# A change to a kernel

A Trainium2 kernel in raw Bass. Each change is traced through the code before it is run; then its result is given, and at the end why.

## The inputs

From the reference program:

~~~python
kernel_name = 'mk_decoder_postln_d2_seqx_r4_600ef4'
~~~

The reference program's inputs, by name, type and shape:

~~~text
x: float32 [2, 1024, 256]
ctx_1024: float32 [2, 77, 256]
mask_Bx1xSxS2_ik0: int32 [2, 1, 1024, 77]
L0_attn_norm_w: float32 [4, 256]
L0_attn_norm_b: float32 [4, 256]
L0_attn_in_proj_w: float32 [4, 256, 1024]
L0_attn_conv_w: float32 [4, 512, 4]
L0_attn_conv_b: float32 [4, 512]
L0_attn_xproj_w: float32 [4, 512, 96]
L0_attn_dtproj_w: float32 [4, 64, 512]
L0_attn_dtproj_b: float32 [4, 512]
L0_attn_A_log: float32 [4, 512, 16]
L0_attn_skip_D: float32 [4, 512]
L0_attn_out_proj_w: float32 [4, 512, 256]
L0_attn_fn_w: float32 [256]
L0_attn_fn_b: float32 [256]
L0_xattn_Wq: float32 [256, 256]
L0_xattn_bq: float32 [256]
L0_xattn_Wk1: float32 [256, 256]
L0_xattn_bk1: float32 [256]
L0_xattn_Wk2: float32 [256, 256]
L0_xattn_bk2: float32 [256]
L0_xattn_Wv1: float32 [256, 256]
L0_xattn_bv1: float32 [256]
L0_xattn_Wv2: float32 [256, 256]
L0_xattn_bv2: float32 [256]
L0_xattn_Wo: float32 [256, 256]
L0_xattn_bo: float32 [256]
L0_xattn_g0: float32 [256]
L0_xattn_beta0: float32 [256]
L0_xattn_g1: float32 [256]
L0_xattn_beta1: float32 [256]
L0_ffn_ln1_scale: float32 [256]
L0_ffn_ln1_shift: float32 [256]
L0_ffn_wq: float32 [256, 256]
L0_ffn_wk: float32 [256, 256]
L0_ffn_wv: float32 [256, 256]
L0_ffn_wo: float32 [256, 256]
L0_ffn_bo: float32 [256]
L0_ffn_ln2_scale: float32 [256]
L0_ffn_ln2_shift: float32 [256]
L0_ffn_gate_w: float32 [256, 8]
L0_ffn_w1: float32 [8, 256, 512]
L0_ffn_w2: float32 [8, 256, 512]
L0_ffn_w3: float32 [8, 512, 256]
L1_attn_Wk: float32 [256, 256]
L1_attn_bk: float32 [256]
L1_attn_Wv: float32 [256, 1024]
L1_attn_bv: float32 [1024]
L1_attn_Wf: float32 [1024, 256]
L1_attn_bf: float32 [256]
L1_xattn_W_Q: float32 [256, 256]
L1_xattn_W_K: float32 [256, 256]
L1_xattn_W_V: float32 [256, 256]
L1_xattn_W_O: float32 [256, 256]
L1_ffn_w_in: float32 [1024, 256]
L1_ffn_w_out: float32 [256, 512]
L1_ffn_w1: float32 [1024, 256]
L1_ffn_w2: float32 [8, 256, 512]
L1_ffn_wg: float32 [2, 256]
L1_ffn_we: float32 [8, 256]
L1_ffn_gb: float32 [2]
L1_ffn_eb: float32 [8]
~~~

## The kernel

This version passes the check below. Parts that the changes do not touch are left out, as marked.

~~~python
from contextlib import ExitStack
import concourse.bass as bass
from concourse import mybir
F32 = mybir.dt.float32
BF16 = mybir.dt.bfloat16
I32 = mybir.dt.int32
FR = mybir.dt.float32r
ALU = mybir.AluOpType
ACT = mybir.ActivationFunctionType
AX_X = mybir.AxisListType.X
P = 128
D = 256
DC = D // P
B = 2
S = 1024
TOK = B * S
NT = TOK // P
BT = S // P
BANK = 512
# ... lines 20 to 22 left out
class Shared:
    def __init__(self, nc, ctx, ins, out):
        self.nc, self.ctx, self.ins, self.out = nc, ctx, ins, out
        self.arena = ctx.enter_context(nc.sbuf_tensor("base", [P, BASE], F32))
        self.psum = ctx.enter_context(nc.psum_tensor("psum", [P, 8, BANK], F32))
# ... lines 28 to 43 left out
    def take(self, pattern, count, **sizes):
        view = self.arena[:, self.top:self.top + count]
        assert view.shape[1] == count, (self.top, count)
        self.top += count
        return view.rearrange(pattern, **sizes) if pattern else view
# ... lines 49 to 64 left out
    def sem(self, name):
        handle = self.nc.alloc_semaphore(name=f"phase{self.phase}_{name}")
        self.phase_sems.append(handle)
        return handle
# ... lines 69 to 75 left out
        eng.affine_select(out=sh.ident, in_=sh.ident, compare_op=ALU.not_equal, fill=1.0, base=0,
                          pattern=[[-1, P]], channel_multiplier=1).then_inc(sh.const_ready, 2)
        eng.affine_select(out=sh.ident_bf, in_=sh.ident_bf, compare_op=ALU.not_equal, fill=1.0, base=0,
                          pattern=[[-1, P]], channel_multiplier=1).then_inc(sh.const_ready, 2)
    return {"pool": pool}
class Norm:
    def __init__(self, sh, name, tiles):
        self.sh = sh
# ... lines 84 to 91 left out
    def stats_tile(self, eng, src, t):
        eng.bn_stats(self.bn[:, t, :], src).then_inc(self.stats, 1)
    def aggregate(self, eng, rep=0):
# ... lines 95 to 101 left out
    def vector(self, eng, src, dst, rep=0, wait_std=True):
# ... lines 103 to 107 left out
    def normalize(self, eng, src, dst, rep=0):
# ... lines 109 to 115 left out
    def scalar(self, eng, rep=0):
# ... lines 117 to 122 left out
class GroupNorm:
    GT = 4
    N = NT // GT
    def __init__(self, sh, name):
        self.sh, self.name = sh, name
# ... lines 128 to 132 left out
        self.made = sh.sem(name + "_made")
        self.stats, self.rooted, self.shifted, self.normed = [], [], [], []
    def use(self):
        run = len(self.stats)
        for kind, sems in (("stats", self.stats), ("rooted", self.rooted), ("shifted", self.shifted), ("normed", self.normed)):
# ... lines 138 to 155 left out
        eng.activation(rstd, rstd, ACT.Exp, scale=-0.5).then_inc(self.rooted[run], 1)
# ... lines 157 to 159 left out
        eng.scalar_tensor_tensor(out=self.shift[:, at], in0=self.mv[:, at, 0], scalar=-1.0, in1=self.rstd[:, at],
                                 op0=ALU.mult, op1=ALU.mult).then_inc(self.shifted[run], 1)
# ... lines 162 to 170 left out
        self.sh = sh
        self.turned, self.taken = sh.sem("turned"), sh.sem("turn_taken")
# ... lines 173 to 185 left out
    def scalar(self, eng, dst, run, scale=None, bias=None):
# ... lines 187 to 204 left out
    eng.matmul(dst, a[0], b[0], start=first, stop=False)
    eng.matmul(dst, a[0], b[1], start=False, stop=False)
    return eng.matmul(dst, a[1], b[0], start=False, stop=last)
def mamba(sh):
    nc, ins, ps = sh.nc, sh.ins, sh.psum
    NB, E, NS, R, KC = 4, 512, 16, 64, 4
# ... lines 211 to 242 left out
    x_rows = sh.take(None, BANK)
# ... lines 244 to 279 left out
    GT, OUT = 19, 23
# ... lines 281 to 310 left out
    def tile_of(f, t):
# ... lines 312 to 325 left out
    order = [k for p in range(HALF) for k in ([] if on_pool(p) else [p]) + ([p - LATE] if p >= LATE and on_pool(p - LATE) else [])]
# ... lines 327 to 331 left out
    def sync(eng):
# ... lines 333 to 338 left out
        def load(i):
            for dst, src in (
                (w_in, ins["L0_attn_in_proj_w"][i].rearrange("(c p) n -> p c n", p=P)),
                (w_x, ins["L0_attn_xproj_w"][i].rearrange("(m p) n -> p m n", p=P)),
                (w_dt[0:R, :], ins["L0_attn_dtproj_w"][i]),
                (cw, ins["L0_attn_conv_w"][i].rearrange("(m p) k -> p m k", p=P)),
                (cb, ins["L0_attn_conv_b"][i].rearrange("(m p) -> p m", p=P)),
                (dtb, ins["L0_attn_dtproj_b"][i].rearrange("(m p) -> p m", p=P)),
                (skip, ins["L0_attn_skip_D"][i].rearrange("(m p) -> p m", p=P)),
                (a_log, ins["L0_attn_A_log"][i].rearrange("(m p) n -> p m n", p=P)),
            ):
                eng.dma_start(dst, src, allow_slow_non_contiguous=True).then_inc(w_loaded, 16)
# ... lines 351 to 476 left out
    def scalar(eng):
# ... lines 478 to 513 left out
        def step(f, m):
# ... lines 515 to 831 left out
    sh.done = (x_done, 1)
    sh.top = mark
    return {"sync": sync, "pool": pool, "scalar": scalar, "vector": vector, "tensor": tensor}
def mamba_out(sh):
    ins, ps = sh.ins, sh.psum
# ... lines 837 to 840 left out
    added = sh.sem("fn_added")
    gn = GroupNorm(sh, "fn")
    run1, run2 = gn.use(), gn.use()
    before = sh.done
    Q = gn.N
    wide = [P, gn.GT, D]
# ... lines 847 to 857 left out
    def pool(eng):
# ... lines 859 to 861 left out
        for q in range(Q):
            rows = x0[:, q * gn.GT:(q + 1) * gn.GT, :]
            eng.tensor_tensor(rows, rows, fb.unsqueeze(1).to_broadcast(wide), ALU.add).then_inc(based, 1)
# ... lines 865 to 874 left out
    def vector(eng):
        eng.wait_ge(*before)
        def affine(q):
            gn.wait_normed(eng, q, run1)
            eng.wait_ge(loaded, 48)
            eng.tensor_tensor(group(q), group(q), fw.unsqueeze(1).to_broadcast(wide), ALU.mult).then_inc(scaled, 1)
# ... lines 881 to 883 left out
            eng.tensor_tensor(sh.x[:, at, :], group(q), x0[:, at, :], ALU.add).then_inc(added, 1)
            eng.wait_ge(added, q + 1)
# ... lines 886 to 895 left out
    sh.done = (gn.normed[run2], NT)
    sh.top = mark
# ... lines 898 to 902 left out
PARTS = 3
# ... lines 904 to 907 left out
class Masks:
    def __init__(self, sh):
        self.sh = sh
        self.mask_q = sh.take(None, P // 2).bitcast(BF16)
        self.made = sh.sem("masks_made")
        self.ready = (self.made, 2)
    def pool(self, eng):
        made = self.made
        eng.memset(self.mask_q, 0.0).then_inc(made, 1)
        eng.wait_ge(made, 1)
        eng.affine_select(out=self.mask_q, in_=self.mask_q, compare_op=ALU.is_ge, fill=-1e30,
                          base=0, pattern=[[-1, P]], channel_multiplier=1).then_inc(made, 1)
def causal_attention(sh, name, dv, scale, v_load, out_tok, staged, sent):
    ps, nc = sh.psum, sh.nc
# ... lines 922 to 926 left out
    SLOTS = 3
# ... lines 928 to 940 left out
    stacked = [sh.sem(f"{name}_stacked{r}") for r in range(SLOTS)]
# ... lines 942 to 951 left out
    cut = [u for u in range(U2) if units2[u][1][0][1] >= 4 * units2[u][0]]
# ... lines 953 to 955 left out
    LAG = 2
    EARLY = U2 * 6 // 8
# ... lines 958 to 963 left out
    def sync(eng, scratch, stacks_wait, v_wait):
        def load_stacks(i):
            for side, (dst, which) in enumerate(((qs, Q_PARTS), (ks, K_PARTS))):
                for blk, part in enumerate(which):
                    src = scratch[side, part, i].rearrange("(h d) s -> d h s", h=G)
                    eng.dma_start(dst[i % SLOTS][blk * DH:(blk + 1) * DH], src).then_inc(stacked[i % SLOTS], 16)
# ... lines 970 to 992 left out
    def pool(eng, start):
        for wait in start:
            eng.wait_ge(*wait)
# ... lines 996 to 1003 left out
    def masks(eng):
        for slot in sent:
            eng.wait_ge(*slot)
        eng.memset(ks[SLOTS - 1][STACK:STACK + PARTS], -1.0).then_inc(s["init"], 1)
        eng.wait_ge(s["init"], 6)
        for i in range(GROUPS):
            for u in cut:
                eng.wait_ge(s["exped"], i * (2 * U2) + 2 * u + 2)
                corner = ex[:, u % RE, :, 0:P]
                eng.affine_select(out=corner, in_=corner, compare_op=ALU.is_ge, fill=0.0, base=0,
                                  pattern=[[0, 2], [1, P]], channel_multiplier=-1).then_inc(s["masked"], 1)
# ... lines 1015 to 1046 left out
    def vector(eng):
# ... lines 1048 to 1054 left out
        def max_parts(i):
# ... lines 1056 to 1060 left out
            eng.tensor_tensor(mr[:, 0], mx[:, 0], mp[:, :, :, 0], ALU.subtract).then_inc(s["max_done"], 1)
# ... lines 1062 to 1064 left out
            eng.tensor_tensor(mp[:, :, :, 2], mr[:, 0], mp[:, :, :, 1], ALU.subtract).then_inc(s["max_done"], 1)
        def output(i, o):
            n = i * OUTS + o
            eng.wait_ge(s["turned"], n + 1)
# ... lines 1069 to 1074 left out
            for t in range(4):
                eng.tensor_tensor(dst(t), src[:, t, :, 0:dv], rc[:, o % 2, t, 0:heads].unsqueeze(2)
                                  .to_broadcast([P, heads, dv]), ALU.mult).then_inc(s["scaled"], 1)
# ... lines 1078 to 1081 left out
        for i in range(GROUPS):
            lo = 0
            for o in range(OUTS):
                if i + 1 < GROUPS:
                    hi = min((last_of[o] + LAG + 3) * U1 // EARLY, U1)
# ... lines 1087 to 1091 left out
    def tensor(eng):
        def score(i, u):
# ... lines 1094 to 1097 left out
            if u == 0:
                eng.wait_ge(stacked[i % SLOTS], (i // SLOTS + 1) * (16 * STACK_DMAS))
# ... lines 1100 to 1115 left out
        def products(i, u, between):
            first_unit = u - 1 if packed else u
            qc, _, o = units2[u]
            if u in cut:
                eng.wait_ge(s["masked"], i * len(cut) + cut.index(u) + 1)
# ... lines 1121 to 1135 left out
        def turn_output(i, o):
# ... lines 1137 to 1140 left out
            mm.then_inc(s["turned"], 1)
# ... lines 1142 to 1144 left out
        for i in range(GROUPS):
# ... lines 1146 to 1150 left out
            for u, (qc, blocks, o) in enumerate(units2):
# ... lines 1152 to 1154 left out
                hi = min((u + 1) * U1 // EARLY, U1) if more else 0
# ... lines 1156 to 1187 left out
def write_parts(sh, name, tasks, scratch, weights, hT, start):
    ps = sh.psum
    st = sh.take("p (r s) -> p r s", 2 * S, r=2)
    rest = sh.take("p (r s) -> p r s", 2 * S, r=2)
    SLOTS = 4
    part = [sh.take(None, SLOTS * S // 2).bitcast(BF16).rearrange("p (r s) -> p r s", r=SLOTS) for _ in range(PARTS)]
    s = {k: sh.sem(f"{name}_{k}") for k in ("projected", "taken", "part0", "rest", "part1", "part2")}
    sent = [sh.sem(f"{name}_sent{r}") for r in range(SLOTS)]
# ... lines 1196 to 1205 left out
    def scalar(eng):
        proj = 0
        for n, (side, m, b, w, bias) in enumerate(tasks):
            if n >= 2:
                eng.wait_ge(s["rest"], n - 1)
            if n >= SLOTS:
                eng.wait_ge(sent[n % SLOTS], (n // SLOTS) * 48)
# ... lines 1213 to 1223 left out
            eng.activation(part[0][:, n % SLOTS, :], st[:, n % 2, :], ACT.Copy).then_inc(s["part0"], 1)
    def vector(eng):
        for n in range(N):
# ... lines 1227 to 1229 left out
            if n >= SLOTS:
                eng.wait_ge(sent[n % SLOTS], (n // SLOTS) * 48)
            eng.tensor_tensor(rest[:, n % 2, :], st[:, n % 2, :], part[0][:, n % SLOTS, :], ALU.subtract)\
                .then_inc(s["rest"], 1)
            eng.wait_ge(s["rest"], n + 1)
            eng.tensor_copy(part[1][:, n % SLOTS, :], rest[:, n % 2, :]).then_inc(s["part1"], 1)
    def pool(eng):
        for n in range(N):
            eng.wait_ge(s["part1"], n + 1)
            if n >= SLOTS:
                eng.wait_ge(sent[n % SLOTS], (n // SLOTS) * 48)
            eng.tensor_tensor(part[2][:, n % SLOTS, :], rest[:, n % 2, :], part[1][:, n % SLOTS, :], ALU.subtract)\
                .then_inc(s["part2"], 1)
    def sync(eng):
        for n, (side, m, b, w, bias) in enumerate(tasks):
            eng.wait_ge(s["part2"], n + 1)
            for j in range(PARTS):
                dst = scratch[side, j, b * NG + 2 * m:b * NG + 2 * m + 2].rearrange("g r s -> (g r) s")
                eng.dma_start(dst, part[j][:, n % SLOTS, :]).then_inc(sent[n % SLOTS], 16)
    n_proj = sum(t[3] is not None for t in tasks)
    return (st, rest), [(sem, 48 * (N // SLOTS)) for sem in sent], {"taken": s["taken"], "sync": sync, "scalar": scalar, "vector": vector, "pool": pool, "tensor": tensor}
def self_attention(sh):
    ins, nm, tn, ps = sh.ins, sh.norm, sh.turn, sh.psum
    before = sh.done
# ... lines 1254 to 1264 left out
    o_done, x_done = sh.sem("f0_o_done"), sh.sem("f0_x_done")
    run, trun, trun2 = nm.use(), tn.use(), tn.use()
# ... lines 1267 to 1275 left out
    def sync(eng):
# ... lines 1277 to 1285 left out
        def stacks_wait(eng):
            for slot in sent:
                eng.wait_ge(*slot)
# ... lines 1289 to 1296 left out
        tn.scalar(eng, hT, trun, scale=ls, bias=lb)
# ... lines 1298 to 1300 left out
    def vector(eng):
# ... lines 1302 to 1313 left out
        for j in range(NT // 2):
            eng.wait_ge(o_done, j + 1)
# ... lines 1316 to 1318 left out
    def tensor(eng):
        eng.wait_ge(*before)
        tn.tensor(eng, lambda t, c: xn[:, t, c * P:(c + 1) * P], trun, lambda e, t: e.wait_ge(nm.normed, run * NT + t + 1))
# ... lines 1322 to 1339 left out
        for t in range(NT):
# ... lines 1341 to 1344 left out
            if t % 2:
                mm.then_inc(o_done, 1)
    wp_taken = wp["taken"]
    sh.done = (x_done, NT // 2)
    sh.top = mark
    return {"sync": sync, "pool": pool, "scalar": scalar, "vector": vector, "tensor": tensor}
EXPERTS, HID = 8, 512
HC = HID // P
CH = TOK // BANK
class TopTwo:
    def __init__(self, sh, name, n):
        self.n = n
        self.order = sh.take(None, n)
        self.a = sh.take("p (t e) -> p t e", NT * n, t=NT)
        self.low = sh.take(None, NT)
        self.step = sh.sem(name + "_step")
        self.steps = 0
    def did(self, ins):
        self.steps += 1
        ins.then_inc(self.step, 1)
    def wait(self, eng):
        eng.wait_ge(self.step, self.steps)
    def start(self, eng):
        for e in range(self.n):
            self.did(eng.memset(self.order[:, e:e + 1], float(self.n - e)))
        self.wait(eng)
    def pick(self, eng, values, best, one):
        wide = [P, NT, self.n]
        self.did(eng.tensor_reduce(best, values, AX_X, ALU.max))
        self.wait(eng)
        self.did(eng.tensor_tensor(self.a, values, best.unsqueeze(2).to_broadcast(wide), ALU.is_equal))
        self.wait(eng)
        self.did(eng.tensor_tensor(self.a, self.a, self.order.unsqueeze(1).to_broadcast(wide), ALU.mult))
        self.wait(eng)
        self.did(eng.tensor_reduce(self.low, self.a, AX_X, ALU.max))
        self.wait(eng)
        self.did(eng.tensor_tensor(one, self.a, self.low.unsqueeze(2).to_broadcast(wide), ALU.is_equal))
        self.wait(eng)
class Places:
    def __init__(self, sh, name, rows, tiles):
        self.sh, self.rows, self.tiles = sh, rows, tiles
        self.halves = tiles * rows // P
# ... lines 1387 to 1394 stand in the diff
        self.both = sh.take("p (t e) -> p t e", n, t=NT)
        self.totals = sh.take("p (e t) -> p e t", n, e=EXPERTS)
        self.up_to = sh.take("p (e t) -> p e t", n, e=EXPERTS)
        self.first = sh.take("p (e t) -> p e t", n, e=EXPERTS)
        self.pos = sh.take("p (t e) -> p t e", n, t=NT)
        self.chosen = sh.take("p (c t e) -> p c t e", 2 * n, c=2, t=NT)
        self.over = sh.take("p (e j) -> p e j", EXPERTS * EXPERTS, e=EXPERTS)
        self.used, self.ends, self.starts = (sh.take(None, EXPERTS) for _ in range(3))
        self.past = sh.take("p (j e) -> p j e", tiles * EXPERTS, j=tiles)
# ... lines 1404 to 1448 stand in the diff
        self.did(eng.tensor_tensor_scan(self.up_to.rearrange("p e t -> p (e t)"), self.reset.rearrange("p e t -> p (e t)"),
                                        self.totals.rearrange("p e t -> p (e t)"), 0.0, ALU.mult, ALU.add))
        self.wait(eng)
        square = [P, EXPERTS, EXPERTS]
        self.did(eng.scalar_tensor_tensor(self.over, self.count[:, 0:EXPERTS].unsqueeze(1).to_broadcast(square), float(self.rows),
                                          self.up_to[:, :, NT - 1:NT].to_broadcast(square), ALU.mult, ALU.is_lt))
        self.did(eng.tensor_tensor(self.first, self.up_to, self.totals, ALU.subtract))
        self.wait(eng)
        self.did(eng.tensor_reduce(self.used, self.over, AX_X, ALU.add))
        self.wait(eng)
        self.did(eng.tensor_tensor_scan(self.ends, self.ones, self.used, 0.0, ALU.mult, ALU.add))
        self.wait(eng)
        spans = [P, self.tiles, EXPERTS]
        self.did(eng.tensor_tensor(self.past, self.count[:, 0:self.tiles].unsqueeze(2).to_broadcast(spans),
                                   self.ends.unsqueeze(1).to_broadcast(spans), ALU.is_ge))
        self.did(eng.tensor_tensor(self.starts, self.ends, self.used, ALU.subtract))
        self.wait(eng)
        self.did(eng.tensor_reduce(self.owner, self.past, AX_X, ALU.add))
        self.did(eng.scalar_tensor_tensor(self.first, self.starts.unsqueeze(2).to_broadcast([P, EXPERTS, NT]), float(self.rows),
                                          self.first, ALU.mult, ALU.add))
        self.wait(eng)
        self.did(eng.tensor_scalar(self.owner_i, self.owner, float(EXPERTS - 1), None, ALU.min))
        assert self.steps == self.OWNERS
        self.did(eng.tensor_tensor(self.pos, rank.rearrange("p (t e) -> p t e", t=NT),
                                   self.first.rearrange("p e t -> p t e"), ALU.add))
        self.wait(eng)
        for c, one in enumerate((one1, one2)):
            self.did(eng.tensor_tensor(self.chosen[:, c], one, self.pos, ALU.mult))
        self.wait(eng)
        self.did(eng.tensor_reduce(self.place.rearrange("p c t -> p (c t)"),
# ... lines 1479 to 1486 stand in the diff
        self.wait(eng)
        self.did(eng.tensor_scalar(self.hi, self.hi, 12582912.0, None, ALU.subtract))
# ... lines 1489 to 1518 stand in the diff
    mark = sh.top
# ... lines 1520 to 1526 stand in the diff
    w_ring = sh.take("p (r n) -> p r n", WR * WN, r=WR)
    w12 = w_ring[:, :, 0:2 * DC * HID].rearrange("p r (w c n) -> p r w c n", w=2, c=DC)
    w3 = w_ring[:, :, 2 * DC * HID:].rearrange("p r (c n) -> p r c n", c=HC)
    xg = sh.take("p (r d) -> p r d", GR * D, r=GR)
    hx = sh.take("p (r c s) -> p r c s", 2 * DC * ROWS, r=2, c=DC)
# ... lines 1532 to 1538 stand in the diff
    one1 = sh.take("p (t e) -> p t e", NT * EXPERTS, t=NT)
    one2 = sh.take("p (t e) -> p t e", NT * EXPERTS, t=NT)
    best, prob = sh.take("p (k t) -> p k t", 2 * NT, k=2), sh.take("p (k t) -> p k t", 2 * NT, k=2)
# ... lines 1542 to 1558 stand in the diff
        eng.dma_start(ls, feature_columns(ins["L0_ffn_ln2_scale"]), allow_slow_non_contiguous=True).then_inc(s["loaded"], 16)
        eng.dma_start(lb, feature_columns(ins["L0_ffn_ln2_shift"]), allow_slow_non_contiguous=True).then_inc(s["loaded"], 16)
        eng.dma_start(acc.rearrange("p t d -> p (t d)"), sh.x_before).then_inc(acc_in, 16)
        rows = x_rows.rearrange("(t p) d -> p t d", p=P)
        for t in range(0, NT, 4):
            eng.wait_ge(nm.normed, run * NT + t + 4)
            eng.dma_start(rows[:, t:t + 4], xn[:, t:t + 4, :]).then_inc(x_sent, 16)
        def load(j):
            owner = eng.value_load(pl.owner_i[0:1, j:j + 1], min_val=0, max_val=EXPERTS - 1)
            r = j % WR
            for k in range(2):
                eng.dma_start(w12[:, r, k], ins[("L0_ffn_w1", "L0_ffn_w2")[k]][bass.ds(owner, 1)]
                              .rearrange("o (c p) n -> p (o c) n", p=P)).then_inc(w_in[r], 16)
            eng.dma_start(w3[:, r], ins["L0_ffn_w3"][bass.ds(owner, 1)].rearrange("o (c p) n -> p (o c) n", p=P))\
                .then_inc(w_in[r], 16)
# ... lines 1574 to 1601 stand in the diff
        tn.scalar(eng, hT, trun, scale=ls, bias=lb)
        eng.wait_ge(top.step, ratio_at)
        eng.activation(prob[:, 1], prob[:, 1], ACT.Exp).then_inc(s["ratio"], 1)
        def take(j):
            eng.wait_ge(s["turned"], j + 1)
            if j >= 2:
                eng.wait_ge(s["ab_done"], 2 * j - 2)
            for c in range(DC):
                eng.activation(hx[:, j % 2, c], ps[:, j % 2, c * ROWS:(c + 1) * ROWS], ACT.Identity,
                               bias=lb[:, c:c + 1], scale=ls[:, c:c + 1]).then_inc(s["taken"], 1)
# ... lines 1612 to 1617 left out
        for j in range(TILES):
            half(2 * j)
            if j + 1 < TILES:
                take(j + 1)
            half(2 * j + 1)
        nm.scalar(eng, run2)
    def vector(eng):
        eng.wait_ge(*before)
        nm.vector(eng, lambda t: sh.x[:, t, :], lambda t: xn[:, t, :], run)
# ... lines 1627 to 1629 left out
        top.wait(eng)
        top.pick(eng, gate, best[:, 0], one1)
        top.did(eng.scalar_tensor_tensor(gate, one1, -1e30, gate, ALU.mult, ALU.add))
        top.wait(eng)
        top.pick(eng, gate, best[:, 1], one2)
        pl.vector_counts(eng, one1, one2)
# ... lines 1636 to 1647 stand in the diff
        top.did(eng.reciprocal(prob[:, 0], prob[:, 0]))
# ... lines 1649 to 1654 stand in the diff
                eng.wait_ge(s["o_done"], v // 2 - 1)
            j, h = v // 2, v % 2
            eng.tensor_tensor(hid[:, j % 2, 2 * h:2 * h + 2].rearrange("p m s -> p (m s)"), silu[:, v % 2],
                              ps[:, 3 + 2 * (v % 2), :], ALU.mult).then_inc(s["hid_made"], 1)
# ... lines 1659 to 1686 stand in the diff
        eng.wait_ge(*before)
        tn.tensor(eng, lambda t, c: xn[:, t, c * P:(c + 1) * P], trun, lambda e, t: e.wait_ge(nm.normed, run * NT + t + 1))
        eng.wait_ge(s["loaded"], 48)
        eng.wait_ge(tn.taken, 8 * trun + 8)
# ... lines 1691 to 1695 left out
        pl.tensor_ranks(eng, rank, total)
        pl.tensor_list(eng, index)
        def turn(j):
            if j < 2:
                eng.wait_ge(pl.step, pl.INDEX)
            else:
                eng.wait_ge(s["taken"], DC * (j - 1))
            for u in range(DC):
                h = DC * j + u
                eng.wait_ge(g_in[h % GR], 16 * (h // GR + 1))
                for c in range(DC):
                    tr = eng.transpose(ps[:, j % 2, c * ROWS + u * P:c * ROWS + (u + 1) * P],
                                       xg[:, h % GR, c * P:(c + 1) * P], sh.ident)
            tr.then_inc(s["turned"], 1)
        def ab(v):
            j, h, r = v // 2, v % 2, v // 2 % WR
            if h == 0:
                eng.wait_ge(s["taken"], DC * (j + 1))
                eng.wait_ge(w_in[r], 48 * (j // WR + 1))
            if v >= 2:
                eng.wait_ge(s["hid_made"], v - 1)
            for m in range(2 * h, 2 * h + 2):
                for w in range(2):
                    for k in range(DC):
                        mm = eng.matmul(ps[:, 2 + 2 * (v % 2) + w, (m % 2) * ROWS:(m % 2 + 1) * ROWS],
                                        w12[:, r, w, k, m * P:(m + 1) * P], hx[:, j % 2, k], start=k == 0, stop=k == DC - 1)
            mm.then_inc(s["ab_done"], 1)
        def out(j):
# ... lines 1724 to 1730 stand in the diff
                                    start=m == 0, stop=m == HC - 1)
            mm.then_inc(s["o_done"], 1)
        turn(0)
        for j in range(TILES):
# ... lines 1735 to 1740 stand in the diff
        out(TILES - 1)
    sh.done = (nm.normed, run2 * NT + NT)
    sh.top = mark
    return {"sync": sync, "pool": pool, "scalar": scalar, "vector": vector, "tensor": tensor}
CK = 77
class Context:
    HC8 = P // DH
    def __init__(self, sh):
        self.sh = sh
# ... lines 1750 to 1752 left out
        self.s = {k: sh.sem("ctx_" + k) for k in ("loaded", "turned", "ready", "heads")}
        self.ready = (self.s["ready"], 1)
    def stage(self):
        s, sh = self.s, self.sh
# ... lines 1757 to 1759 left out
        def pool(eng):
# ... lines 1761 to 1763 left out
            eng.affine_select(out=self.of_head, in_=self.of_head, compare_op=ALU.is_ge, fill=0.0, base=0,
                              pattern=[[-DH, self.HC8]], channel_multiplier=1).then_inc(s["heads"], 1)
            eng.wait_ge(s["heads"], 2)
            eng.affine_select(out=self.of_head, in_=self.of_head, compare_op=ALU.is_ge, fill=0.0, base=DH - 1,
                              pattern=[[DH, self.HC8]], channel_multiplier=-1).then_inc(s["heads"], 1)
        def tensor(eng):
# ... lines 1770 to 1776 left out
            mm.then_inc(s["turned"], 1)
        def scalar(eng):
            eng.wait_ge(s["turned"], 1)
            eng.activation(self.rows.rearrange("p c s -> p (c s)"), sh.psum[:, 0, 0:DC * B * CK], ACT.Copy).then_inc(s["ready"], 1)
        self.before = sh.done
        sh.done = self.ready
        return {"sync": sync, "pool": pool, "tensor": tensor, "scalar": scalar}
def query_softmax_attention(sh):
    ins, tn, ps, cx = sh.ins, sh.turn, sh.psum, sh.context
    before = sh.done
    mark = sh.top
    hT = sh.take("p (c s) -> p c s", DC * TOK, c=DC)
# ... lines 1789 to 1805 left out
    base = sh.take("p (t d) -> p t d", NT * D, t=NT)
    gn = GroupNorm(sh, "qn")
    Q = gn.N
    wide = [P, gn.GT, D]
# ... lines 1810 to 1827 left out
    def pool(eng):
# ... lines 1829 to 1832 left out
        eng.affine_select(out=own, in_=own, compare_op=ALU.is_ge, fill=0.0, base=0,
                          pattern=[[P, KT], [-CK, H8], [0, DH]], channel_multiplier=1).then_inc(s["own"], 1)
        eng.wait_ge(s["own"], 2)
        eng.affine_select(out=own, in_=own, compare_op=ALU.is_ge, fill=0.0, base=CK - 1,
                          pattern=[[-P, KT], [CK, H8], [0, DH]], channel_multiplier=-1).then_inc(s["own"], 1)
# ... lines 1838 to 1889 left out
    def vector(eng):
        steps = [0]
        def did(ins_):
            steps[0] += 1
            ins_.then_inc(s["step"], 1)
            eng.wait_ge(s["step"], steps[0])
        eng.wait_ge(cx.s["heads"], 3)
        for n in range(4):
            j, m = n // 2, n % 2
            for b in range(B):
                eng.wait_ge(s["moved"], 2 * n + b + 1)
                eng.tensor_tensor(kh[:, j, m, b], kf[:, j, m, b],
                                  cx.of_head.unsqueeze(2).to_broadcast([P, H8, CK]), ALU.mult).then_inc(s["k_ready"], 1)
# ... lines 1903 to 1940 left out
        def first_affine(n):
            gn.wait_normed(eng, n, runs[0])
            rows_o = o[:, group(n), :]
            eng.tensor_tensor(rows_o, rows_o, affine["g0"].unsqueeze(1).to_broadcast(wide), ALU.mult).then_inc(s["scaled"], 1)
            eng.wait_ge(s["scaled"], n + 1)
            eng.tensor_tensor(rows_o, rows_o, affine["beta0"].unsqueeze(1).to_broadcast(wide), ALU.add).then_inc(s["affine"], 1)
# ... lines 1947 to 1962 left out
        def second_affine(n):
            gn.wait_normed(eng, n, runs[1])
            rows_o = o[:, group(n), :]
            eng.tensor_tensor(rows_o, rows_o, affine["g1"].unsqueeze(1).to_broadcast(wide), ALU.mult).then_inc(s["scaled"], 1)
            eng.wait_ge(s["scaled"], Q + n + 1)
            eng.wait_ge(s["based"], n + 1)
            eng.tensor_tensor(rows_o, rows_o, base[:, group(n), :], ALU.add).then_inc(s["affine"], 1)
# ... lines 1970 to 2057 left out
    sh.done = (gn.normed[runs[2]], NT)
    sh.top = mark
    return {"sync": sync, "pool": pool, "scalar": scalar, "vector": vector, "tensor": tensor}
def masked_cross_attention(sh):
    ins, nm, tn, ps, cx = sh.ins, sh.norm, sh.turn, sh.psum, sh.context
    before = sh.done
# ... lines 2064 to 2087 left out
    run, t1, t2 = nm.use(), tn.use(), tn.use()
# ... lines 2089 to 2093 left out
    def pool(eng):
# ... lines 2095 to 2097 left out
        eng.affine_select(out=own, in_=own, compare_op=ALU.is_ge, fill=0.0, base=0,
                          pattern=[[P, KT], [-CK, H8], [0, DH]], channel_multiplier=1).then_inc(s["own"], 1)
        eng.wait_ge(s["own"], 2)
        eng.affine_select(out=own, in_=own, compare_op=ALU.is_ge, fill=0.0, base=CK - 1,
                          pattern=[[-P, KT], [CK, H8], [0, DH]], channel_multiplier=-1).then_inc(s["own"], 1)
# ... lines 2103 to 2113 left out
    def scalar(eng):
# ... lines 2115 to 2126 left out
        def take_turned(t, half):
            sh.wait_apart(eng, s["turned"], t * 2 + half + 1)
# ... lines 2129 to 2145 left out
    def vector(eng):
# ... lines 2147 to 2149 left out
        eng.tensor_scalar(mask, mask, 0.0, -1e30, ALU.is_equal, ALU.mult).then_inc(s["mask_ready"], 1)
# ... lines 2151 to 2153 left out
        for m in range(DC):
            eng.wait_ge(s["moved"], m + 1)
            for b in range(B):
                shape = [P, 8, CK]
                eng.tensor_tensor(kh[:, b, m], kT[:, m, b * CK:(b + 1) * CK].unsqueeze(1).to_broadcast(shape),
                                  cx.of_head.unsqueeze(2).to_broadcast(shape), ALU.mult).then_inc(s["k_ready"], 1)
# ... lines 2160 to 2167 left out
        def scores(t, r):
            sh.wait_apart(eng, s["s_done"], t + 1)
            quarters = [P, 4, 4, CK]
            eng.tensor_tensor(sc[:, r].rearrange("p (a h) k -> p a h k", a=4),
                              ps[:, 0:4, 0:4 * CK].rearrange("p a (h k) -> p a h k", h=4),
                              mask[:, bass.ds(t, 1), :].unsqueeze(1).to_broadcast(quarters), ALU.add).then_inc(s["masked"], 1)
# ... lines 2174 to 2183 left out
        def body(t, r, more):
# ... lines 2185 to 2192 left out
            eng.tensor_tensor(o[:, bass.ds(t, 1), :].rearrange("p o (h n) -> p (o h) n", h=HEADS), src[:, :, 0:DH],
                              rc[:, r].unsqueeze(2).to_broadcast([P, HEADS, DH]), ALU.mult).then_inc(s["scaled"], 1)
        tiles(eng, body)
        for j in range(NT // 2):
            eng.wait_ge(s["o_done"], j + 1)
# ... lines 2198 to 2201 left out
    def tensor(eng):
# ... lines 2203 to 2238 left out
        def turn(t, r, half):
# ... lines 2240 to 2246 left out
            mm.then_inc(s["turned"], 1)
# ... lines 2248 to 2277 left out
        for t in range(NT):
# ... lines 2279 to 2281 left out
            if t % 2:
                mm.then_inc(s["o_done"], 1)
    sh.done = (nm.normed, run * NT + NT)
    sh.top = mark
    return {"sync": sync, "pool": pool, "scalar": scalar, "vector": vector, "tensor": tensor}
def gelu_attention(sh):
    ins, nm, tn, ps = sh.ins, sh.norm, sh.turn, sh.psum
    before = sh.done
# ... lines 2290 to 2314 left out
    o_turned, o_done, x_done, gelu_done = (sh.sem("l1_" + k) for k in ("o_turned", "o_done", "x_done", "gelu_done"))
    run, trun = nm.use(), tn.use()
# ... lines 2317 to 2327 left out
    sh.top = inner
# ... lines 2329 to 2378 left out
        for sem in v_sent:
# ... lines 2380 to 2425 left out
    sh.done = (nm.normed, run * NT + NT)
    sh.top = mark
    return {"sync": sync, "pool": pool, "scalar": scalar, "vector": vector, "tensor": tensor}
def routed_ffn(sh):
    ins, nm, tn, ps = sh.ins, sh.norm, sh.turn, sh.psum
    before = sh.done
# ... lines 2432 to 2438 left out
    w3 = sh.take_parts("p (r c n) -> p r c n", 2 * HC * D, r=2, c=HC)
# ... lines 2440 to 2464 left out
    run, trun = nm.use(), tn.use()
    wide = [P, NT, EXPERTS]
# ... lines 2467 to 2570 left out
                eng.tensor_tensor(sh.x[:, n, :], sh.x[:, n, :], out(c, t), ALU.add).then_inc(s["added"], 1)
# ... lines 2572 to 2653 left out
    sh.done = (nm.normed, run * NT + NT)
    sh.top = mark
# ... lines 2656 to 2660 left out
    sh.masks = Masks(sh)
    return {"pool": sh.masks.pool}
def context_rows(sh):
    sh.context = Context(sh)
# ... lines 2665 to 2667 left out
    normed, last = sh.done
# ... lines 2669 to 2706 left out
        sh = Shared(nc, ctx, ins, out)
# ... lines 2708 to 2743 left out
~~~

## The check

Each version is built for the chip and then run in the instruction-level simulator with its race detector on. The run must end, and the outputs must be finite and agree with the reference within bounds. A version can fail by a data race, a semaphore race, a deadlock, NaN or inf, wrong values, a read of memory that it has not written, or a refusal by the build. The simulator fills memory that was never written with NaN and refuses most reads of bytes that still belong to an earlier tile.

## Change 1, to the kernel above

~~~diff
--- before.py
+++ after.py
@@ -1387,8 +1387,8 @@
         n = NT * EXPERTS
         self.count = sh.take(None, P)
         self.count_i = sh.take(None, P).bitcast(I32)
-        self.line = sh.take(None, 2 * NT)
-        self.line_i = sh.take(None, 2 * NT).bitcast(I32)
+        self.line = sh.take(None, 1)
+        self.line_i = sh.take(None, 2 + 2 * NT).bitcast(I32)
         self.before = sh.take(None, P)
         self.reset = sh.take("p (e t) -> p e t", n, e=EXPERTS)
         self.ones = sh.take(None, EXPERTS)
@@ -1404,45 +1404,61 @@
         self.owner = sh.take(None, tiles)
         self.owner_i = sh.take(None, tiles).bitcast(I32)
         self.place = sh.take("p (c t) -> p c t", 2 * NT, c=2)
-        self.place_i = sh.take("p (c t) -> p c t", 2 * NT, c=2).bitcast(I32)
         self.hi = sh.take(None, 2 * NT)
         self.lo = sh.take(None, 2 * NT)
-        self.slot = sh.take("p (a l) -> p a l", 2 * NT * P, a=2 * NT)
-        self.token = sh.take("p (a j) -> p a j", 2 * NT * self.halves, a=2 * NT)
-        self.index_i = sh.take(None, self.halves).bitcast(I32)
+        na, nh = 2 * NT, self.halves
+        self.slot = sh.take(None, na * P // 2).bitcast(BF16).rearrange("p (a l) -> p a l", a=na)
+        self.inside = sh.take(None, na * nh // 2).bitcast(BF16).rearrange("p (a j) -> p a j", a=na)
+        self.token = sh.take(None, na * nh).bitcast(BF16).rearrange("p (a k j) -> p a k j", a=na, k=2)
+        self.share = sh.take(None, 3 * na * nh // 2).bitcast(BF16).rearrange("p (a k j) -> p a k j", a=na, k=3)
+        self.part = sh.take(None, 3 * na // 2).bitcast(BF16).rearrange("p (k a) -> p k a", k=3)
+        self.rest = sh.take("p (k a) -> p k a", 2 * na, k=2)
+        self.tile_of = sh.take(None, na)
+        self.spare = sh.take(None, 1)
+        self.found = sh.take("p (k j) -> p k j", 2 * nh, k=2)
+        self.empty = sh.take(None, nh)
+        self.weight3 = sh.take("p (k j) -> p k j", 3 * nh, k=3)
+        self.weight = sh.take(None, nh)
+        self.index_i = sh.take(None, nh).bitcast(I32)
+        self.target_i = sh.take(None, nh).bitcast(I32)
         self.made, self.ranked, self.listed = (sh.sem(f"{name}_{k}") for k in ("counts_made", "ranked", "listed"))
+        self.shared = sh.sem(name + "_shared")
         self.step = sh.sem(name + "_place_step")
         self.steps = 0
     def pool(self, eng):
         made = self.made
         eng.iota(self.count_i, [[1, P]], base=0, channel_multiplier=0).then_inc(made, 1)
+        eng.iota(self.line_i[:, 0:1], [[1, 1]], base=1, channel_multiplier=1).then_inc(made, 1)
         for c in range(2):
-            eng.iota(self.line_i[:, c * NT:(c + 1) * NT], [[P, NT]], base=0, channel_multiplier=1).then_inc(made, 1)
+            eng.iota(self.line_i[:, 2 + c * NT:2 + (c + 1) * NT], [[1, NT]], base=0, channel_multiplier=0).then_inc(made, 1)
         eng.memset(self.before, 1.0).then_inc(made, 1)
         eng.memset(self.reset, 1.0).then_inc(made, 1)
         eng.memset(self.ones, 1.0).then_inc(made, 1)
-        eng.wait_ge(made, 6)
+        eng.wait_ge(made, 7)
         eng.affine_select(out=self.before, in_=self.before, compare_op=ALU.is_ge, fill=0.0, base=-1,
                           pattern=[[1, P]], channel_multiplier=-1).then_inc(made, 1)
         eng.memset(self.reset[:, :, 0:1], 0.0).then_inc(made, 1)
         eng.tensor_copy(self.count, self.count_i).then_inc(made, 1)
-        eng.tensor_copy(self.line, self.line_i).then_inc(made, 1)
+        eng.tensor_copy(self.line, self.line_i[:, 0:1]).then_inc(made, 1)
+        eng.tensor_copy(self.tile_of, self.line_i[:, 2:2 + 2 * NT]).then_inc(made, 1)
+        eng.wait_ge(made, 12)
+        eng.tensor_scalar(self.spare, self.line, float(TOK), None, ALU.add).then_inc(made, 1)
     def did(self, ins):
         self.steps += 1
         ins.then_inc(self.step, 1)
     def wait(self, eng):
         eng.wait_ge(self.step, self.steps)
-    BOTH, OWNERS, PLACES, SLOTS, INDEX = 1, 12, 17, 24, 26
+    BOTH, OWNERS, SLOTS, SHARES, INDEX = 1, 12, 25, 38, 28
     def vector_counts(self, eng, one1, one2):
         self.did(eng.tensor_tensor(self.both, one1, one2, ALU.add))
     def tensor_ranks(self, eng, rank, total):
-        eng.wait_ge(self.made, 10)
+        eng.wait_ge(self.made, 13)
         eng.wait_ge(self.step, self.BOTH)
         flat = self.both.rearrange("p t e -> p (t e)")
         eng.matmul(total, self.sh.ones_row, flat, start=True, stop=True)
         eng.matmul(rank, self.before, flat, start=True, stop=True).then_inc(self.ranked, 1)
     def vector_places(self, eng, one1, one2, rank, total):
-        eng.wait_ge(self.made, 10)
+        eng.wait_ge(self.made, 13)
         eng.wait_ge(self.ranked, 1)
         self.did(eng.tensor_copy(self.totals, total.rearrange("p (t e) -> p e t", t=NT)))
         self.wait(eng)
@@ -1479,8 +1495,6 @@
                                    self.chosen.rearrange("p c t e -> p (c t) e"), AX_X, ALU.add))
         self.wait(eng)
         places = self.place.rearrange("p c t -> p (c t)")
-        self.did(eng.tensor_copy(self.place_i.rearrange("p c t -> p (c t)"), places))
-        assert self.steps == self.PLACES
         self.did(eng.tensor_scalar(self.hi, places, 0.5 - P / 2, 1.0 / P, ALU.add, ALU.mult))
         self.wait(eng)
         self.did(eng.tensor_scalar(self.hi, self.hi, 12582912.0, None, ALU.add))
@@ -1489,30 +1503,71 @@
         self.wait(eng)
         self.did(eng.scalar_tensor_tensor(self.lo, self.hi, -float(P), places, ALU.mult, ALU.add))
         wide = [P, 2 * NT, self.halves]
-        self.did(eng.tensor_tensor(self.token, self.hi.unsqueeze(2).to_broadcast(wide),
+        self.did(eng.tensor_tensor(self.inside, self.hi.unsqueeze(2).to_broadcast(wide),
                                    self.count[:, 0:self.halves].unsqueeze(1).to_broadcast(wide), ALU.is_equal))
         self.wait(eng)
-        self.did(eng.tensor_tensor(self.token, self.token, self.line.unsqueeze(2).to_broadcast(wide), ALU.mult))
+        self.did(eng.tensor_tensor(self.token[:, :, 0], self.inside, self.tile_of.unsqueeze(2).to_broadcast(wide), ALU.mult))
+        self.did(eng.tensor_scalar(self.token[:, :, 1], self.inside, self.line, None, ALU.mult))
         full = [P, NT, P]
         for c in range(2):
             at = slice(c * NT, (c + 1) * NT)
             self.did(eng.tensor_tensor(self.slot[:, at], self.lo[:, at].unsqueeze(2).to_broadcast(full),
                                        self.count.unsqueeze(1).to_broadcast(full), ALU.is_equal))
-        assert self.steps == self.SLOTS + 1
+        assert self.steps == self.SLOTS, self.steps
     def tensor_list(self, eng, index):
         for c in range(2):
-            eng.wait_ge(self.step, self.SLOTS + c)
+            eng.wait_ge(self.step, self.SLOTS - 1 + c)
             for a in range(c * NT, (c + 1) * NT):
-                mm = eng.matmul(index, self.slot[:, a], self.token[:, a], start=a == 0, stop=a == 2 * NT - 1)
+                mm = eng.matmul(index, self.slot[:, a], self.token[:, a].rearrange("p k j -> p (k j)"),
+                                start=a == 0, stop=a == 2 * NT - 1)
         mm.then_inc(self.listed, 1)
     def vector_list(self, eng, index):
         eng.wait_ge(self.listed, 1)
-        self.did(eng.tensor_copy(self.index_i, index))
-        assert self.steps == self.INDEX
-    def place_of(self, c, t):
-        return bass.IndirectOffsetOnAxis(ap=self.place_i[:, c, t:t + 1], axis=0)
+        found = self.found
+        self.did(eng.tensor_copy(found.rearrange("p k j -> p (k j)"), index))
+        self.wait(eng)
+        self.did(eng.scalar_tensor_tensor(found[:, 0], found[:, 0], float(P), found[:, 1], ALU.mult, ALU.add))
+        self.wait(eng)
+        self.did(eng.tensor_scalar(self.index_i, found[:, 0], 1.0, 0.0, ALU.subtract, ALU.max))
+        assert self.steps == self.INDEX, self.steps
+        self.did(eng.tensor_scalar(self.empty, found[:, 0], 0.0, self.spare, ALU.is_equal, ALU.mult))
+        self.wait(eng)
+        self.did(eng.scalar_tensor_tensor(self.target_i, found[:, 0], 1.0, self.empty, ALU.subtract, ALU.add))
+    def vector_shares(self, eng, prob):
+        part, rest = self.part, self.rest
+        self.did(eng.tensor_copy(part[:, 0], prob))
+        self.wait(eng)
+        self.did(eng.tensor_tensor(rest[:, 0], prob, part[:, 0], ALU.subtract))
+        self.wait(eng)
+        self.did(eng.tensor_copy(part[:, 1], rest[:, 0]))
+        self.wait(eng)
+        self.did(eng.tensor_tensor(rest[:, 1], rest[:, 0], part[:, 1], ALU.subtract))
+        self.wait(eng)
+        self.did(eng.tensor_copy(part[:, 2], rest[:, 1]))
+        self.wait(eng)
+        wide = [P, 2 * NT, self.halves]
+        for k in range(3):
+            self.did(eng.tensor_tensor(self.share[:, :, k], self.inside, part[:, k].unsqueeze(2).to_broadcast(wide), ALU.mult))
+        assert self.steps == self.SHARES, self.steps
+    def tensor_shares(self, eng, weights):
+        eng.wait_ge(self.step, self.SHARES)
+        for a in range(2 * NT):
+            mm = eng.matmul(weights, self.slot[:, a], self.share[:, a].rearrange("p k j -> p (k j)"),
+                            start=a == 0, stop=a == 2 * NT - 1)
+        mm.then_inc(self.shared, 1)
+    def vector_weights(self, eng, weights):
+        eng.wait_ge(self.shared, 1)
+        w3 = self.weight3
+        self.did(eng.tensor_copy(w3.rearrange("p k j -> p (k j)"), weights))
+        self.wait(eng)
+        self.did(eng.tensor_tensor(self.weight, w3[:, 1], w3[:, 2], ALU.add))
+        self.wait(eng)
+        self.did(eng.tensor_tensor(self.weight, self.weight, w3[:, 0], ALU.add))
+        self.wait(eng)
     def rows_at(self, h):
         return bass.IndirectOffsetOnAxis(ap=self.index_i[:, h:h + 1], axis=0)
+    def targets_at(self, h):
+        return bass.IndirectOffsetOnAxis(ap=self.target_i[:, h:h + 1], axis=0)
 def experts(sh):
     nc, ins, nm, tn, ps = sh.nc, sh.ins, sh.norm, sh.turn, sh.psum
     before = sh.done
@@ -1520,7 +1575,7 @@
     ROWS = DC * P
     TILES = (2 * TOK + EXPERTS * (ROWS - 1)) // ROWS
     WN = 2 * DC * HID + HC * D
-    WR, GR, PAIRS = 3, 6, 8
+    WR, GR = 3, 6
     acc = sh.take("p (t d) -> p t d", NT * D, t=NT)
     hT = sh.take("p (c s) -> p c s", DC * TOK, c=DC)
     xn = sh.take("p (t d) -> p t d", NT * D, t=NT)
@@ -1532,7 +1587,6 @@
     silu = sh.take("p (r s) -> p r s", 2 * BANK, r=2)
     hid = sh.take("p (r m s) -> p r m s", 2 * HC * ROWS, r=2, m=HC)
     ys = sh.take("p (r s) -> p r s", 2 * BANK, r=2)
-    gy = sh.take("p (r c d) -> p r c d", PAIRS * 2 * D, r=PAIRS, c=2)
     gw = sh.take("p (c e) -> p c e", DC * EXPERTS, c=DC)
     ls, lb = sh.take(None, DC), sh.take(None, DC)
     gate = sh.take("p (t e) -> p t e", NT * EXPERTS, t=NT)
@@ -1542,17 +1596,18 @@
     top = TopTwo(sh, "moe", EXPERTS)
     pl = Places(sh, "moe", ROWS, TILES)
     x_rows = nc.dram_tensor("moe_x_rows", [TOK, D], F32, kind="Internal").ap()
-    y_rows = nc.dram_tensor("moe_y_rows", [TILES * ROWS, D], F32, kind="Internal").ap()
+    sums = nc.dram_tensor("moe_sums", [TOK + P, D], F32, kind="Internal").ap()
     s = {k: sh.sem("moe_" + k) for k in ("loaded", "gated", "ratio", "turned", "taken", "ab_done", "silued", "hid_made",
-                                      "o_done", "y_copied", "first_added", "added")}
-    acc_in, x_sent = sh.sem("moe_acc_in"), sh.sem("moe_x_sent")
+                                      "o_done", "y_copied", "begun")}
+    acc_in, x_sent, sums_begun = sh.sem("moe_acc_in"), sh.sem("moe_x_sent"), sh.sem("moe_sums_begun")
     w_in = [sh.sem(f"moe_w_in{r}") for r in range(WR)]
     g_in = [sh.sem(f"moe_g_in{r}") for r in range(GR)]
     y_sent = [sh.sem(f"moe_y_sent{r}") for r in range(2)]
-    y_in = [sh.sem(f"moe_y_in{r}") for r in range(PAIRS)]
+    sum_in = [sh.sem(f"moe_sum_in{q}") for q in range(NT // 4)]
     run, run2, trun = nm.use(), nm.use(), tn.use()
     ratio_at = EXPERTS + 1 + 5 + 1 + 5 + 1
-    rank, total, index = ps[:, 1, 0:P], ps[:, 1, P:2 * P], ps[:, 1, 2 * P:2 * P + pl.halves]
+    rank, total, index = ps[:, 1, 0:P], ps[:, 1, P:2 * P], ps[:, 1, 2 * P:2 * P + 2 * pl.halves]
+    weights = ps[:, 7, 0:3 * pl.halves]
     def sync(eng):
         eng.wait_ge(*before)
         eng.dma_start(gw, ins["L0_ffn_gate_w"].rearrange("(c p) e -> p c e", p=P)).then_inc(s["loaded"], 16)
@@ -1574,28 +1629,45 @@
         eng.wait_ge(pl.step, pl.OWNERS)
         for j in range(WR):
             load(j)
-        y_tiles = y_rows.rearrange("(j u p) d -> j p u d", u=DC, p=P)
-        for j in range(TILES):
-            if j + WR < TILES:
-                eng.wait_ge(s["o_done"], j + 1)
-                load(j + WR)
-            eng.wait_ge(s["y_copied"], j + 1)
-            eng.dma_start(y_tiles[j], ys[:, j % 2].rearrange("p (u d) -> p u d", u=DC)).then_inc(y_sent[j % 2], 16)
+        sum_tiles = sums.rearrange("(t p) d -> p t d", p=P)
+        eng.wait_ge(s["begun"], NT)
+        eng.dma_start(sum_tiles[:, 0:NT], acc).then_inc(sums_begun, 16)
+        eng.dma_start(sum_tiles[:, NT:NT + 1], acc[:, 0:1]).then_inc(sums_begun, 16)
+        for j in range(TILES - WR):
+            eng.wait_ge(s["o_done"], j + 1)
+            load(j + WR)
+        for r in range(2):
+            eng.wait_ge(y_sent[r], 32 * ((TILES + 1 - r) // 2))
+        for q in range(NT // 4):
+            eng.dma_start(acc[:, 4 * q:4 * q + 4], sum_tiles[:, 4 * q:4 * q + 4]).then_inc(sum_in[q], 16)
     def pool(eng):
         pl.pool(eng)
+        eng.wait_ge(*before)
+        eng.wait_ge(acc_in, 16)
+        for t in range(NT):
+            eng.tensor_tensor(acc[:, t, :], acc[:, t, :], sh.x[:, t, :], ALU.add).then_inc(s["begun"], 1)
         eng.wait_ge(x_sent, 16 * NT // 4)
         eng.wait_ge(pl.step, pl.INDEX)
-        for h in range(pl.halves):
-            if h >= GR:
-                eng.wait_ge(s["turned"], h // DC - GR // DC + 1)
-            eng.indirect_dma_start(xg[:, h % GR], None, x_rows, pl.rows_at(h)).then_inc(g_in[h % GR], 16)
-        for r in range(2):
-            eng.wait_ge(y_sent[r], 16 * ((TILES + 1 - r) // 2))
-        for t in range(NT):
-            if t >= PAIRS:
-                eng.wait_ge(s["added"], t - PAIRS + 1)
-            for c in range(2):
-                eng.indirect_dma_start(gy[:, t % PAIRS, c], None, y_rows, pl.place_of(c, t)).then_inc(y_in[t % PAIRS], 16)
+        def gather(j):
+            if j >= GR // DC:
+                eng.wait_ge(s["turned"], j - GR // DC + 1)
+            for h in range(DC * j, DC * j + DC):
+                eng.indirect_dma_start(xg[:, h % GR], None, x_rows, pl.rows_at(h)).then_inc(g_in[h % GR], 16)
+        def add_rows(j):
+            eng.wait_ge(s["y_copied"], DC * (j + 1))
+            if j == 0:
+                eng.wait_ge(sums_begun, 32)
+            else:
+                eng.wait_ge(y_sent[(j - 1) % 2], 32 * ((j - 1) // 2 + 1))
+            for u in range(DC):
+                eng.indirect_dma_start(sums, pl.targets_at(DC * j + u), ys[:, j % 2, u * D:(u + 1) * D], None,
+                                       compute_op=ALU.add).then_inc(y_sent[j % 2], 16)
+        for j in range(TILES):
+            gather(j)
+            if j >= GR // DC:
+                add_rows(j - GR // DC)
+        for j in range(TILES - GR // DC, TILES):
+            add_rows(j)
     def scalar(eng):
         nm.scalar(eng, run)
         eng.wait_ge(s["loaded"], 48)
@@ -1636,12 +1708,7 @@
         top.did(eng.tensor_tensor(prob[:, 1], best[:, 1], best[:, 0], ALU.subtract))
         assert top.steps == ratio_at, top.steps
         pl.vector_places(eng, one1, one2, rank, total)
-        eng.wait_ge(acc_in, 16)
-        for t in range(NT // 2):
-            eng.tensor_tensor(acc[:, t, :], acc[:, t, :], sh.x[:, t, :], ALU.add).then_inc(s["first_added"], 1)
         pl.vector_list(eng, index)
-        for t in range(NT // 2, NT):
-            eng.tensor_tensor(acc[:, t, :], acc[:, t, :], sh.x[:, t, :], ALU.add).then_inc(s["first_added"], 1)
         eng.wait_ge(s["ratio"], 1)
         top.did(eng.tensor_scalar(prob[:, 0], prob[:, 1], 1.0, None, ALU.add))
         top.wait(eng)
@@ -1649,6 +1716,7 @@
         top.wait(eng)
         top.did(eng.tensor_tensor(prob[:, 1], prob[:, 1], prob[:, 0], ALU.mult))
         top.wait(eng)
+        pl.vector_shares(eng, prob.rearrange("p k t -> p (k t)"))
         def half(v):
             eng.wait_ge(s["silued"], v + 1)
             if v >= 4:
@@ -1659,28 +1727,21 @@
         def copy(j):
             eng.wait_ge(s["o_done"], j + 1)
             if j >= 2:
-                eng.wait_ge(y_sent[j % 2], 16 * (j // 2))
-            eng.tensor_copy(ys[:, j % 2], ps[:, 6 + j % 2, :]).then_inc(s["y_copied"], 1)
+                eng.wait_ge(y_sent[j % 2], 32 * (j // 2))
+            for u in range(DC):
+                eng.tensor_scalar(ys[:, j % 2, u * D:(u + 1) * D], ps[:, 6 + j % 2, u * D:(u + 1) * D],
+                                  pl.weight[:, DC * j + u:DC * j + u + 1], None, ALU.mult).then_inc(s["y_copied"], 1)
         for j in range(TILES):
             half(2 * j)
             if j:
                 copy(j - 1)
+            else:
+                pl.vector_weights(eng, weights)
             half(2 * j + 1)
         copy(TILES - 1)
-        eng.wait_ge(s["first_added"], NT)
-        for t in range(NT + 2):
-            if t < NT:
-                eng.wait_ge(y_in[t % PAIRS], 32 * (t // PAIRS + 1))
-                eng.scalar_tensor_tensor(acc[:, t, :], gy[:, t % PAIRS, 0], prob[:, 0, t:t + 1], acc[:, t, :], ALU.mult, ALU.add)\
-                    .then_inc(s["first_added"], 1)
-            if 1 <= t <= NT:
-                u = t - 1
-                eng.wait_ge(s["first_added"], NT + u + 1)
-                eng.scalar_tensor_tensor(acc[:, u, :], gy[:, u % PAIRS, 1], prob[:, 1, u:u + 1], acc[:, u, :], ALU.mult, ALU.add)\
-                    .then_inc(s["added"], 1)
-            if t >= 2:
-                eng.wait_ge(s["added"], t - 1)
-                nm.stats_tile(eng, acc[:, t - 2, :], t - 2)
+        for t in range(NT):
+            eng.wait_ge(sum_in[t // 4], 16)
+            nm.stats_tile(eng, acc[:, t, :], t)
         nm.aggregate(eng, run2)
         nm.normalize(eng, lambda t: acc[:, t, :], lambda t: sh.x[:, t, :], run2)
     def tensor(eng):
@@ -1724,7 +1785,7 @@
             r = j % WR
             eng.wait_ge(s["hid_made"], 2 * j + 2)
             if j >= 2:
-                eng.wait_ge(s["y_copied"], j - 1)
+                eng.wait_ge(s["y_copied"], DC * (j - 1))
             for u in range(DC):
                 for m in range(HC):
                     mm = eng.matmul(ps[:, 6 + j % 2, u * D:(u + 1) * D], hid[:, j % 2, m, u * P:(u + 1) * P], w3[:, r, m, :],
@@ -1735,6 +1796,8 @@
             ab(2 * j)
             if j:
                 out(j - 1)
+            else:
+                pl.tensor_shares(eng, weights)
             if j + 1 < TILES:
                 turn(j + 1)
             ab(2 * j + 1)
~~~

### Trace

1. Hunks in order.
 - `Places.__init__`: `line` becomes 1 column and `line_i` 34. `place_i` goes. `slot` and `token` become bf16, and `inside`, `share` and `part` are new, in bf16. `spare`, `found`, `empty`, `weight3`, `weight` and `target_i` are new.
 - `pool`: `made` counts to 13.
 - Constants: SLOTS 25, SHARES 38, INDEX 28.
 - `vector_places`, `tensor_list` and `vector_list` are rewritten. `vector_shares`, `tensor_shares` and `vector_weights` are new (bank 7, semaphore `shared`).
 - `experts`: `gy`, `y_rows` and `y_in` go. DRAM `sums` [2176, 256], `begun`, `sums_begun` and `sum_in` arrive.
 - Sync seeds `sums` and reads it back. Pool adds `x` into `acc`, gathers, then scatter-adds from `ys`.
 - Vector scales the rows by `weight`. Tensor waits on `DC * (j - 1)` and runs `tensor_shares` at j=0.

2. Sizes: TILES = (4096 + 8*255)//256 = 23, halves = 46, na = 32. `slot` takes 2048 words = 4096 bf16 = 32*128. `inside` takes 736 = 1472 bf16. `token` takes 1472 = 2944 bf16 = 32*2*46. `share` takes 2208 = 4416 bf16 = 32*3*46. `part` takes 48 = 96 bf16. All views fit. `gy` frees 4096 words, so space shrinks.

3. `made`: iotas give 1 to 4 (count, line, two halves) and memsets 5 to 7. The wait on 7 matches. Then come affine_select 8, memset 9, and copies 10, 11 and 12. The wait on 12 precedes the `spare` add, which gives 13. Both readers wait on 13. `spare` = p + 1 + 2048.

4. `step`: both is 1, totals 2, scan 3, over 4, first 5, used 6, ends 7, past 8, starts 9, owner 10, first 11, owner_i 12 (OWNERS holds). Then pos is 13, chosen 14 and 15, place 16, hi 17 to 19, lo 20, inside 21, token 22 and 23, slot 24 and 25. `assert self.steps == self.SLOTS` holds, and the tensor waits of 24 and 25 cover each half of `slot`. Next are found 26, stt 27, index_i 28 (INDEX holds), empty 29 and target_i 30. Shares run: parts 31 to 35, share 36 to 38 (SHARES holds).

5. Are the listed numbers exact in bf16? `tile_of` is at most 15 and `line` at most 128, and `slot` is 0 or 1. `found[:, 0]` becomes 128*t + p + 1. A taken slot yields index 128t + p. An empty slot yields 0 for `index_i` and -1 + p + 1 + 2048 = 2048 + p for `target_i`. The last is 2175, inside 2176 rows.

6. Weights: `prob` is split into three bf16 parts with fp32 residues and summed as parts 1 + 2, then 0. The order (k t) matches a = c*NT + t. `weight[:, DC*j+u]` is [P,1] fp32, a legal Vector scalar, and the other input is one PSUM tensor. Empty slots get weight 0 times a finite row. Precision holds.

7. PSUM. `index` occupies columns 256 to 347 of bank 1. `turn(1)` overwrites bank 1 only after step 28, while the read is step 26. `weights` uses bank 7. The first later writer there is `out(1)`, which waits `hid_made` 4. That comes from `half(3)`, after `vector_weights` and `half(1)` on Vector. Bank 7 is closed by that wait. For `out(2)` the wait is `y_copied` 2, both copies of tile 0; for `out(22)` it is 42, tile 20's. Both agree.

8. Removed waits: `first_added`, `added` and `y_in` guarded `acc` and `gy`. `acc` is now ordered by `acc_in`, `begun` 16, `sums_begun` 32 (waited by Pool before the first scatter), then full `y_sent`, then `sum_in[q]` 16 before the statistics. Sync's overwrite of `acc` follows its read through Pool's wait and the scatters.

9. Could Pool deadlock? `gather(0..2)` run freely. `gather(3)` needs `turned` 1, then `add_rows(0)` needs `y_copied` 2. Tensor reaches `out(0)` after `ab(2)`, which needs tile 1 gathered. Vector's `copy(2)` waits `y_sent[0]` 32, which `add_rows(0)` supplies. Middle trip j=10: `gather(10)` needs `turned` 8, then `add_rows(7)` needs 16. Tail: `add_rows(20..22)` follow all gathers. Final waits are 32*12 = 384 and 32*11 = 352, matching 12 even and 11 odd tiles. `tensor_shares` waits 38, issued before `half(0)`. No cycle appears.

10. `target_i` is step 30 with no wait in `vector_list`. Vector's later wait on 31 precedes every `y_copied`, which Pool awaits, so the read is ordered. `y_sent` is shared by the two DMAs of one tile, and every waiter asks for the full 32 increment. Tile j starts only after tile j-1 is complete, so totals from different tiles cannot mix.

11. Are targets unique inside one scatter? A half belongs to one expert, and `one1` and `one2` never choose the same expert for a token. Empty entries use 2048 + p, distinct by partition. One DMA is clean.

12. Are the two scatters of one tile ordered? `for u in range(DC)` issues `pl.targets_at(DC * j)` and `pl.targets_at(DC * j + 1)` with no wait between. Live tokens differ, since both halves serve one expert. Padding does not: where both halves are empty at partition p, both read and write `sums[2048 + p]`. Live assignments number 4096, at most 32 of the 46 halves when full, so 14 halves' worth of slots are padding. An expert region has under 256 padding slots; a tile beyond all owners is wholly empty. With 23 tiles, reaching no empty tile needs the rounded counts to sum to 23, an extreme split of 4096. Normal counts leave tiles such as j=22 with h=44 and h=45 both targeting rows 2048 to 2175.

13. Does the queue order these? The Trainium skill's DMA page says two DMAs through one engine are not ordered, and that an accumulating DMA beside another access of the same bytes must wait for the earlier semaphore. The wait on `y_sent[(j - 1) % 2]` orders tiles, not halves. The addends are zero and those rows are never read back, so values survive; the overlapping accesses remain.

14. `pl.pool(eng)` writes before any wait on `before`, and `gy`'s removal moves its targets 4096 words lower. Whether the previous phase still uses those bytes is in lines left out, so nothing rests on it.

15. Counts, numerics, banks and progress close. The remaining fault is the unordered pair of accumulating scatters on the spare rows, met at the first tile where both halves have padding at the same partition. It changes no output, so it would show only as a race report. A data race is the forecast, with real doubt over whether same-queue accumulates into indexed rows are reported.

Verdict before the run: it fails with a data race (chance of passing: 46 in 100).

### Result

The version failed with a data race.

~~~text
RaceCondition: Single-core race (core 0)
READ(moe_sums) without proper synchronization with prior op WRITE(moe_sums) that updates phase2_moe_y_sent0 to 48, but this READ only waited on phase2_moe_y_sent0 >= 32 since its last clear or decrement (1040 increments before that are not counted). Both are SDMA packets (numbered per (queue, engine) ring, over the whole run, in the order their producers registered them): prior is packet #16 on SWDGE queue 0 (qPoolDynamic) engine 0; current is packet #17 on SWDGE queue 0 (qPoolDynamic) engine 0: same ring (engine 0), but no packet from #16 up to (not including) #17 carries DMB, and a bit on th [cut]
Prior Instruction I-32709 :  PL DMACopy out=[dt.float32@moe_sums_set:[[256, 2176], [1, 256]]] in=[dt.float32@arena2_set+27296:[[48000, 128], [1, 256]], dt.int32@arena2_set+37786:[[48000, 128], [1, 1]], R[Pool_last_index_32707]] queue=qPoolDynamic mode=Copy oob_is_err=True cce_op=AluOpType.add single_packet=False ant_dge_precooked=False  update:S[phase2_moe_y_sent0]+=16
Current Instruction I-32712 :  PL DMACopy out=[dt.float32@moe_sums_set:[[256, 2176], [1, 256]]] in=[dt.float32@arena2_set+27552:[[48000, 128], [1, 256]], dt.int32@arena2_set+37787:[[48000, 128], [1, 1]], R[Pool_last_index_32710]] queue=qPoolDynamic mode=Copy oob_is_err=True cce_op=AluOpType.add single_packet=False ant_dge_precooked=False  update:S[phase2_moe_y_sent0]+=16
~~~

## Trying a fix

Step 12 found this fault. `phase2_moe_y_sent0` to 48 is tile 2's u=0 scatter; #17 is its u=1 scatter, holding only tile 0's 32. One repair is to complete the first half's 16 increments before the second reads its targets, padding included.

~~~diff
--- before.py
+++ after.py
@@ -1661,4 +1661,6 @@
                 eng.wait_ge(y_sent[(j - 1) % 2], 32 * ((j - 1) // 2 + 1))
             for u in range(DC):
+                if u:
+                    eng.wait_ge(y_sent[j % 2], 32 * (j // 2) + 16 * u)
                 eng.indirect_dma_start(sums, pl.targets_at(DC * j + u), ys[:, j % 2, u * D:(u + 1) * D], None,
                                        compute_op=ALU.add).then_inc(y_sent[j % 2], 16)
~~~

For tile 2 the new wait is 32 + 16 = 48, exactly the prior scatter's full completion; the second half's 16 increments come only after it. Totals stay 32 per tile, so the waits in `copy`, in the next tile and in Sync keep their meaning. Pool waits only on a DMA it has already issued, so no cycle arises. The remaining risk is a later fault, in the readback into `acc` or in the values, that this stop hid. Chance of passing: 86 in 100.

The patched version passed the check.

The run confirms that the wait on 48 in tile 2, and its like in the other tiles, closes the race and that no later fault was hidden; the patched version was not run on a chip. The patch cures the fault for the check. It gives up the overlap of a tile's two scatters, also where they share no row. Separate spare rows per half, with `sums` and `spare` enlarged to match, would be another place; that was not run.

## Why change 1 failed

The rule that decides the case is in the Trainium skill's DMA page: an accumulate reads its destination and writes it later, so another access of the same bytes must wait for the earlier DMA's full semaphore. Within one ring a read after an earlier write is not ordered.

Before the change this phase's DMAs accumulated no rows. Each tile was stored by a plain DMA to its own rows of `y_rows`, and Pool gathered them only after the full `y_sent` totals.

A chip's output would not be harmed: the clashing rows get zero addends and lie past the NT tiles read back. That follows from the code; not run.

On a chip. Only the checker objects to this; by the code and the pages no harm to the result on a chip follows (not run).

The trace in hindsight. The forecast was right, and steps 12 and 13 decided it. The result settles the doubt in step 15: same-queue accumulates through indices are reported. It also places the first report at tile 2, where step 12 used j=22 as its example. The pass of the patched version bears out the counts, among them `step` 25, 28 and 38, `made` 13 and the final waits of 384 and 352. Step 14 rested on left-out lines and said so.

To carry over. Where a DMA accumulates, list the rows that its entries target, padding included, and look for a wait on the earlier DMA's full count between it and any other access that can share a row, even when the addends are zero and the queue is the same.
